# A change to a kernel

A Trainium2 kernel in raw Bass. Each change is traced through the code before it is run; then its result is given, and at the end why.

## The inputs

From the reference program:

~~~python
kernel_name = 'mk_adaln_d2_jaxref_r8_f4f94f'
~~~

The reference program's inputs, by name, type and shape:

~~~text
L0_attn_hidden_states: float32 [8, 512, 128]
L0_attn_Wq: float32 [128, 1024]
L0_attn_Wk: float32 [128, 256]
L0_attn_Wv: float32 [128, 256]
L0_attn_Wo: float32 [1024, 128]
L0_ffn_gate_w: float32 [8, 128]
L0_ffn_w1: float32 [8, 128, 512]
L0_ffn_w2: float32 [8, 512, 128]
L0_c: float32 [8, 128]
L0_wmod: float32 [128, 768]
L1_attn_w_q: float32 [128, 128]
L1_attn_w_k: float32 [128, 128]
L1_attn_w_v: float32 [128, 128]
L1_attn_w_o: float32 [128, 128]
L1_attn_rel_emb: float32 [65, 8]
L1_ffn_W1: float32 [8, 128, 512]
L1_ffn_b1: float32 [8, 512]
L1_ffn_W2: float32 [8, 512, 128]
L1_ffn_b2: float32 [8, 128]
L1_ffn_Wr: float32 [128, 8]
L1_ffn_br: float32 [8]
L1_c: float32 [8, 128]
L1_wmod: float32 [128, 768]
~~~

## The kernel

This version passes the check below. Parts that the changes do not touch are left out, as marked.

~~~python
from contextlib import ExitStack
import concourse.bass as bass
import numpy as np
# ... lines 4 to 9 stand in the diff
P = 128
B, S, D = 8, 512, 128
NT = S // P
# ... lines 13 to 19 left out
GRP = 4
E, F = 8, 512
FC = F // P
CAP = 2 * S // E
HALF = 4
# ... lines 25 to 28 left out
NU = H0 // GRP * NT
AUX, CTX = 6, 7
BACKS = 4
PARTS_K, PARTS_Q = (0, 0, 1, 1, 0, 2), (0, 1, 0, 1, 2, 0)
ROWS = HD1 * len(PARTS_K)
# ... lines 34 to 39 stand in the diff
        self.engine, self.seen = engine, {}
    def wait_ge(self, sem, value):
        if value > self.seen.get(sem.name, 0):
            self.engine.wait_ge(sem, value)
            self.seen[sem.name] = value
# ... lines 45 to 47 left out
    def mark(self, ins):
        self.n += 1
        ins.then_inc(self.sem, 1)
    def wait(self):
        self.waits.wait_ge(self.sem, self.n)
class Step:
    def __init__(self, kind, **of):
        self.kind = kind
        self.of = of
        self.aux = self.pool = self.n = None
# ... lines 58 to 60 left out
    def __init__(self, aux=0, pool=0):
        self.steps, self.aux, self.pool, self.count = [], aux, pool, {}
    def add(self, kind, aux=0, pool=0, **of):
        s = Step(kind, **of)
        s.aux, s.n = self.aux, self.count.get(kind, 0)
        self.aux += aux
        self.pool += pool
        s.pool = self.pool
        self.count[kind] = s.n + 1
        self.steps.append(s)
        return s
# ... lines 72 to 81 left out
def shape_constants():
# ... lines 83 to 85 left out
    out = {
# ... lines 87 to 90 left out
        "chunk_mask": (p[None, :] % CH == p[:, None] // HD1).astype(np.float32),
        "iota": np.tile(np.arange(P, dtype=np.float32), (P, 1)),
        "iota_col": p[:, None].astype(np.float32),
    }
# ... lines 95 to 100 stand in the diff
    return out
def band_index():
    i = np.arange(CH)[:, None]
    e = np.arange(BAND_W)[None, :] - BAND_E0
    return np.clip(e - i, -RMAX, 0) + RMAX
def build(nc, t, out):
    ctx = ExitStack()
    with ctx:
        def sb(name, shape, dt=F32):
            return ctx.enter_context(nc.sbuf_tensor(name, shape, dt))
        def semaphore(name):
            return ctx.enter_context(nc.semaphore(name))
        psum = ctx.enter_context(nc.psum_tensor("psum", [P, 8, BANK], F32))
        xT = sb("xT", [P, B * S])
        ffw = sb("ffw", [P, 2 * E * F])
        w1 = ffw[:, 0:E * F].rearrange("p (e f) -> p e f", e=E)
        w2 = ffw[:, E * F:2 * E * F].rearrange("p (e c d) -> p e c d", e=E, c=FC)
        arena = sb("arena", [P, ARENA])
        ident = sb("ident", [P, P])
        ident_bf = sb("ident_bf", [P, P], BF16)
        neg_ident = sb("neg_ident", [P, P], BF16)
        ones_bf = sb("ones_bf", [P, P], BF16)
# ... lines 123 to 125 left out
        mod = sb("mod", [P, 2, 6, B])
# ... lines 127 to 132 left out
        hT = sb("hT", [P, 2, S])
# ... lines 134 to 149 left out
        def carve(shape, restart=False):
            if restart:
                Arena.at = 0
            n = int(np.prod(shape))
            a = arena[:, Arena.at:Arena.at + n]
            Arena.at += n
            assert Arena.at <= ARENA, Arena.at
            names = "abcd"[:len(shape)]
            if len(shape) == 1:
                return a
            return a.rearrange(f"p ({' '.join(names)}) -> p {' '.join(names)}",
                               **{k: v for k, v in zip(names, shape)})
# ... lines 162 to 182 left out
        Arena.at = attention_at
# ... lines 184 to 196 left out
        Arena.at = tables_at
# ... lines 198 to 210 left out
        Arena.at = back_at
# ... lines 212 to 225 left out
        sc, gt, eq1, cum1, ex, rw0, rw1, top = (
            small[:, 2 * E + k * NT * E:2 * E + (k + 1) * NT * E].rearrange("p (n e) -> p n e", n=NT)
# ... lines 228 to 241 stand in the diff
            tok = xn1 if L else xn[:, b * NT:(b + 1) * NT, :]
            z = b % 2 if L else which == "f"
            return (tok, SC_A, SH_A, z) if which == "a" else (tok, SC_B, SH_B, z)
# ... lines 245 to 262 left out
        order = Order(pool=4)
        add = order.add
        st_of, centered, normed_h, tokened = {}, {}, {}, {}
        projected, rotated, value_of, out_of, routed, late_of = {}, {}, {}, {}, {}, {}
        cm_at, cm_counts = {}, {"v": 0, "a": 0}
# ... lines 268 to 274 stand in the diff
                L, what, b, i, z = (p[k] for k in ("L", "what", "b", "i", "z"))
# ... lines 276 to 297 left out
        def norm(L, which, b):
            normed_h[L, which, b] = add("norm", aux=1, L=L, which=which, b=b)
# ... lines 300 to 383 left out
        def spread_steps(side, steps, first, last):
            for k, f in enumerate(steps):
                side.setdefault(first + k * (last - first + 1) // len(steps), []).append(f)
# ... lines 387 to 393 left out
        side = {-1: first + [all_x, lambda: add("constant_parts", pool=3)]}
# ... lines 395 to 474 left out
        def qmask(a):
            qmask_of[a] = add("qmask", pool=GRP, a=a)
        def back1(b):
            back1_of[b] = add("back1", aux=1, b=b)
# ... lines 479 to 486 stand in the diff
                B * NU: [lambda: back1(B - 1), lambda: finish1(B - 1)]}
# ... lines 488 to 493 left out
        for a in range(2, B * NG):
            n = NT * (a - 2) + 2
            side.setdefault(n, []).append(lambda a=a: qmask(a))
# ... lines 497 to 532 stand in the diff
        v_constants = [s for s in order.steps if s.kind == "v_constants"][0]
# ... lines 534 to 547 stand in the diff
        aux_full, aux_drained, pool_done, dve_chain = (
            semaphore(n) for n in ("aux_full", "aux_drained", "pool_done", "dve_chain"))
        x_full, x_loaded, moments_ready, normed, rot_a, swapped, key_rest = (
            semaphore(n) for n in ("x_full", "x_loaded", "moments_ready", "normed", "rot_a", "swapped", "key_rest"))
        scored, colmax_dve, colmax_act, diag_ready, shifted, prob_ready, ctx_full, ctx_drained, recip, folded = (
            semaphore(n) for n in ("scored", "colmax_dve", "colmax_act", "diag_ready", "shifted", "prob_ready",
                                   "ctx_full", "ctx_drained", "recip", "folded"))
        colmax_ready = {"v": colmax_dve, "a": colmax_act}
        r_shift, r_exp, router_done, e_shift, e_exp, rw_ready = (
            semaphore(n) for n in ("r_shift", "r_exp", "router_done", "e_shift", "e_exp", "rw_ready"))
        split_cast, parts_cast, onehot_ready, gathered, xin_done, gate_full, gate_done = (
            semaphore(n) for n in ("split_cast", "parts_cast", "onehot_ready", "gathered", "xin_done", "gate_full",
                                   "gate_done"))
# ... lines 561 to 569 stand in the diff
            eng.wait_ge(meet, 5 * (s.n + 1))
        def stack_value(b):
            return 16 * 6 * (b // 2 + 1)
        def drained(s):
            return s.aux + 1
# ... lines 575 to 585 left out
        with nc.Block() as block:
            @block.sync
            def _(sp):
# ... lines 589 to 598 left out
                sp.dma_start(rope0, t["rope0"]).then_inc(d_w0, 16)
                sp.dma_start(wq, t["Wq"]).then_inc(d_w0, 16)
                sp.dma_start(wv, t["Wv"]).then_inc(d_w0, 16)
                sp.dma_start(causal_f, t["causal"]).then_inc(d_x, 16)
                sp.dma_start(xn[:, NT:B * NT, :], x_tok[:, NT:B * NT, :]).then_inc(d_x, 16)
                wo_src = t["Wo"].rearrange("(m half a c p) d -> m half p c a d", m=KV0 // 2, half=2, a=2, c=2)
                for m in range(KV0 // 2):
                    for half in range(2):
                        for c in range(2):
# ... lines 608 to 613 stand in the diff
                        if s.n == 0:
                            sp.dma_start(iota, t["iota"]).then_inc(d_iota, 16)
                            sp.dma_start(iota_col, t["iota_col"]).then_inc(d_iota, 16)
                            sp.dma_start(w1, t["L0_w1"].rearrange("e d f -> d e f")).then_inc(d_ff0, 16)
                            sp.dma_start(w2, t["L0_w2"].rearrange("e (c p) d -> p e c d", p=P)).then_inc(d_ff0, 16)
                            for dst, src in ((wq1, "w_qT"), (wk1, "w_kT"), (wv1, "w_vT"), (wo1, "w_oT"),
                                             (fold, "fold"), (rope1, "rope1"), (band, "band"),
                                             (chunk_mask, "chunk_mask")):
# ... lines 622 to 636 stand in the diff
                        w.wait_ge(pool_done, s.pool)
                        if what == "query":
                            sp.dma_start(q_dram[b], qf).then_inc(d_qf, 16)
                        sp.dma_start(parts_dram[b, which], part[:, which, :, :]).then_inc(d_parts[what], 16)
                        w.wait_ge(d_parts[what], 16 * (b + 1))
                        if b < 2:
                            w.wait_ge(y_done, 2 * E)
                        else:
                            w.wait_ge(scored, UNITS + (b - 1) * NU)
                        for r, pp in enumerate(parts_of):
                            row = 64 * (b % 2) + HD1 * r
                            sp.dma_start(stack[row:row + HD1, :, :],
                                         parts_dram[b, which, :, pp, :].rearrange("(h d) s -> d h s", h=H1)).then_inc(
                                             d_stack[b % 2][what], 16)
                    elif s.kind == "qload":
                        a = s["a"]
                        b, g = divmod(a, NG)
                        if a >= 2:
                            w.wait_ge(pool_done, qmask_of[a - 2].pool)
# ... lines 656 to 665 stand in the diff
            def _(pe):
                w = Waits(pe)
                def mm(o, lhsT, rhs, start, stop=True):
                    return pe.matmul(o, lhsT, rhs, start=start, stop=stop, skip_group_check=True)
                w.wait_ge(silu_ready, 1)
                w.wait_ge(d_const, CONST)
# ... lines 672 to 690 left out
                for s in order.steps:
# ... lines 692 to 948 left out
                    elif k == "finish1":
                        w.wait_ge(aux_drained, max(s.aux, drained(back1_of[s["b"]])))
                        mm(psum[:, AUX, :], wo1, ctx1T, True).then_inc(aux_full, 1)
                    elif k == "router1":
                        b = s["b"]
                        w.wait_ge(d_router, 48)
                        w.wait_ge(aux_drained, max(s.aux, drained(normed_h[1, "f", b])))
                        for n in range(NT):
# ... lines 957 to 1013 stand in the diff
                w.wait_ge(d_const, CONST)
                act.activation(mod_e[:, :, :], modc[:, :, :], ACT.Exp, scale=-1.0).then_inc(mod_exp, 1)
                for s in order.steps:
# ... lines 1017 to 1019 left out
                    elif k == "xload":
                        b = s["b"]
                        w.wait_ge(x_full, b + 1)
                        act.copy(xT[:, b * S:(b + 1) * S], psum[:, b % 4, :]).then_inc(x_loaded, 1)
# ... lines 1024 to 1029 stand in the diff
                        _, sc_row, sh_row, z = tokens_of(L, s["which"], b)
                        w.wait_ge(mod_ready, 1)
                        w.wait_ge(aux_full, s.aux + 1)
                        act.activation(hT[:, z, :], psum[:, AUX, :], ACT.Identity, scale=mod[:, L, sc_row, b:b + 1],
                                       bias=mod[:, L, sh_row, b:b + 1]).then_inc(aux_drained, 1)
# ... lines 1035 to 1107 left out
                    elif k == "gather":
                        b = s["b"]
                        for q in range(2):
                            w.wait_ge(gathered, 2 * b + q + 1)
                            act.activation(xin[:, 4 * q:4 * q + 4, b, :],
                                           psum[:, 2 * (b % 2) + q, :].rearrange("p (x c) -> p x c", x=4),
                                           ACT.Identity, scale=mod[:, 0, SC_B, b:b + 1],
                                           bias=mod[:, 0, SH_B, b:b + 1]).then_inc(xin_done, 1)
                    elif k == "up0":
                        r = s["r"]
# ... lines 1118 to 1144 stand in the diff
                chain = Chain(w, dve_chain)
                dve.memset(ones_bf[:, :], 1.0)
                w.wait_ge(d_const, CONST)
# ... lines 1148 to 1175 left out
                for s in order.steps:
# ... lines 1177 to 1352 left out
                    elif k == "slots":
                        r = s["r"]
                        w.wait_ge(d_iota, 32)
                        w.wait_ge(backed, r - 3)
                        w.wait_ge(slots_full, r + 1)
                        dve.tensor_scalar(back[:, r % BACKS, :], psum[:, r % 4, :], iota_col[:, 0:1], None,
                                          ALU.is_equal).then_inc(back_ready, 1)
                    elif k == "back" and s["x"] == E - 1:
                        b = s["b"]
                        cols = slice(b * S, (b + 1) * S)
# ... lines 1363 to 1368 stand in the diff
                        dve.tensor_tensor(v_head[:, s["b"] % 2, :, 0:HD1],
                                          psum[:, AUX, :].rearrange("p (a d) -> p a d", d=HD1),
                                          rel0_row.unsqueeze(1).to_broadcast([P, NT * H1, HD1]),
# ... lines 1372 to 1397 left out
                    elif k == "router1":
# ... lines 1399 to 1422 left out
                        dve.tensor_tensor(ex, sc, top[:, :, 0:1].to_broadcast([P, NT, E]), ALU.subtract).then_inc(
                            e_shift, 1)
                    elif k == "weights1":
# ... lines 1426 to 1428 left out
                        chain.mark(dve.tensor_tensor(ex, ex, gt, ALU.mult))
                        chain.wait()
# ... lines 1431 to 1461 stand in the diff
                chain = Chain(w, pool_done)
# ... lines 1463 to 1471 left out
                for s in order.steps:
# ... lines 1473 to 1566 left out
                    elif k == "before_gather":
# ... lines 1568 to 1575 left out
                        chain.mark(pool.tensor_tensor(parts[z][:, 2, :], tok, parts[z][:, 1, :], ALU.subtract))
# ... lines 1577 to 1583 stand in the diff
    a = {k: np.ascontiguousarray(v) for k, v in inputs.items()}
    arrays = {
        "x": a["L0_attn_hidden_states"], "Wq": a["L0_attn_Wq"], "Wk": a["L0_attn_Wk"], "Wv": a["L0_attn_Wv"],
        "Wo": a["L0_attn_Wo"], "gateT": a["L0_ffn_gate_w"].T, "L0_w1": a["L0_ffn_w1"], "L0_w2": a["L0_ffn_w2"],
        "L0_cT": a["L0_c"].T, "L0_wmod": a["L0_wmod"], "L1_cT": a["L1_c"].T, "L1_wmod": a["L1_wmod"],
# ... lines 1589 to 1596 stand in the diff
    nc = bacc.Bacc("TRN2", target_bir_lowering=False, num_devices=1)
# ... lines 1598 to 1606 left out
~~~

## The check

Each version is built for the chip and then run in the instruction-level simulator with its race detector on. The run must end, and the outputs must be finite and agree with the reference within bounds. A version can fail by a data race, a semaphore race, a deadlock, NaN or inf, wrong values, a read of memory that it has not written, or a refusal by the build. The simulator fills memory that was never written with NaN and refuses most reads of bytes that still belong to an earlier tile. The race detector takes semaphore waits and drains, with what follows from them, as order. Queue order serves between TensorE's matmuls and transposes, except in the row-tile case below; on another engine it does not order a compute instruction's write after an earlier compute instruction's read, whatever the distance. It also counts as data races, when nothing orders them, two engines on one PSUM bank and 32-partition quadrant, reads included; two matmuls from different row tiles of one tiling mode into one bank and quadrant; and two Pool instructions in which different Q7 cores both read or both write the same 16 partitions, the cores being counted from each operand's start partition. A wait on an engine's compute instruction covers its earlier compute instructions. Most reads of SBUF or PSUM bytes last written under another tensor's name are refused, padding included.

## Change 1, to the kernel above

~~~diff
--- before.py
+++ after.py
@@ -4,6 +4,7 @@
 from concourse import mybir
 F32 = mybir.dt.float32
 BF16 = mybir.dt.bfloat16
+U32 = mybir.dt.uint32
 ALU = mybir.AluOpType
 ACT = mybir.ActivationFunctionType
 AX = mybir.AxisListType
@@ -34,6 +35,13 @@
 SH_A, SC_A, GA_A, SH_B, SC_B, GA_B = range(6)
 QUAD = 32
 TABLES1 = QUAD + 2 * S + 4 * D + BAND_W + (NCH + 2) * P + P + 1 + HD1
+SLOTS = 256
+TILES = 2 * B * S // SLOTS + E - 1
+TILES_OF = B * S // SLOTS
+ROW = D + 4
+PACK = 2 * F + FC + D
+PACKS, SENT = 3, 4
+TABLE2 = NT * E + 2 * NT + TILES_OF + TILES
 ARENA = 27360
 class Waits:
     def __init__(self, engine):
@@ -95,6 +103,16 @@
     fold = np.zeros((P, QUAD), np.float32)
     fold[p, p % HD1] = 1.0
     out["fold"] = fold
+    out["before"] = (p[:, None] < p[None, :]).astype(np.float32)
+    n = np.arange(NT)
+    out["table2"] = np.concatenate([
+        np.tile(np.arange(E) * B * S + 1, (P, NT)),
+        (np.arange(2)[:, None] * B * S + n[None, :] * P).reshape(1, -1) + p[:, None],
+        np.tile(np.arange(TILES_OF) * SLOTS, (P, 1)),
+        np.tile(np.arange(TILES), (P, 1))], 1).astype(np.float32)
+    empty = np.zeros((SLOTS, ROW), np.uint32)
+    empty[:, D] = 2 * B * S
+    out["empty"] = empty.view(np.float32)
     keep = np.ones((P, NT * E), np.float32)
     keep[:, 0::E] = 0.0
     out["keep"] = keep
@@ -228,14 +246,50 @@
             for k in range(1, 9))
         rw = [rw0, rw1]
         ngt = small[:, 2 * E + 9 * NT * E:2 * E + 9 * NT * E + NT]
-        hid1 = carve([2, FC, S], restart=True)
-        acc = carve([2, NT, D])
-        b1 = carve([E, FC])
-        b2 = carve([D])
-        rwT = carve([2, S])
-        out_tok = carve([2, NT, D])
+        class Left:
+            at = 0
+        def leave(shape):
+            n = int(np.prod(shape))
+            a = ffw[:, Left.at:Left.at + n]
+            Left.at += n
+            assert Left.at <= 2 * E * F
+            names = "abcd"[:len(shape)]
+            if len(shape) == 1:
+                return a
+            return a.rearrange(f"p ({' '.join(names)}) -> p {' '.join(names)}",
+                               **{k: v for k, v in zip(names, shape)})
+        x_tokens = leave([B, NT, D])
+        gain = leave([B, D])
+        sent_row = leave([2, 2, NT, ROW])
+        table2 = leave([TABLE2])
+        first_row = table2[:, 0:NT * E].rearrange("p (n e) -> p n e", n=NT)
+        token_row = table2[:, NT * E:NT * E + 2 * NT].rearrange("p (k n) -> p k n", k=2)
+        full_tiles = table2[0:1, NT * E + 2 * NT:NT * E + 2 * NT + TILES_OF]
+        tile_no = table2[0:1, NT * E + 2 * NT + TILES_OF:]
+        earlier_f = leave([P])
+        earlier = leave([P // 2]).bitcast(BF16)
+        mask_bf = leave([NT * E // 2]).bitcast(BF16)
+        rank_base = leave([B + 1, E])
+        dest = leave([2, 2, NT]).bitcast(U32)
+        place, is_high, low_w = (leave([NT, E]) for _ in range(3))
+        high, low = leave([NT]), leave([NT])
+        pack = carve([PACKS, PACK], restart=True)
+        got = carve([SENT, SLOTS // P, ROW])
+        got_T = carve([2, SLOTS])
+        hid1 = carve([2, FC, SLOTS])
+        y_sum = carve([2, SLOTS // P, D])
+        y_out = carve([SENT, SLOTS // P, D])
+        both = carve([B, 2, NT, D])
+        more = carve([E, TILES_OF])[0:1]
+        tiles_of, tiles_to = carve([E])[0:1], carve([E])[0:1]
+        passed = carve([TILES, E])[0:1]
+        tile_expert, tile_first, tile_unit = (carve([TILES])[0:1] for _ in range(3))
+        expert_no, unit_no = carve([TILES]).bitcast(U32)[0:1], carve([TILES]).bitcast(U32)[0:1]
         parts_dram = nc.dram_tensor("qk_parts", (B, 2, P, 3, S), BF16, kind="Internal").ap()
         q_dram = nc.dram_tensor("q_rotated", (B, P, S), F32, kind="Internal").ap()
+        sent = nc.dram_tensor("sent", ((E + 1) * B * S, ROW), F32, kind="Internal").ap()
+        sent_tiles = sent.rearrange("(u r) c -> u r c", r=SLOTS)
+        y_dram = nc.dram_tensor("y_rows", (2 * B * S, D), F32, kind="Internal").ap()
         out_v = out.rearrange("b (n p) d -> p (b n) d", p=P)
         x_tok = t["x"].rearrange("b (n p) d -> p (b n) d", p=P)
         def tokens_of(L, which, b):
@@ -268,7 +322,7 @@
         units = []
         turned = {"n": 0, "pending": [], "last": [None, None]}
         sel_at, split_at, parts_at, h1_made, value1_of, expanded, finished = {}, {}, {}, {}, {}, {}, {}
-        gm_of, turn_of, back1_of, qmask_of = {}, {}, {}, {}
+        gm_of, turn_of, back1_of, qmask_of, hrow_of, rank_of, gains_of = {}, {}, {}, {}, {}, {}, {}
         def finish_rotations():
             while turned["pending"]:
                 p = turned["pending"].pop(0)
@@ -479,8 +533,15 @@
         def finish1(b):
             finished[b] = add("finish1", aux=1, b=b)
         def route2(b):
+            def hrow():
+                hrow_of[b] = add("hrow", aux=1, b=b)
+            def rank():
+                rank_of[b] = add("rank", aux=1, b=b)
             return [lambda: tokens(1, "f", b), lambda: stat(1, "f", b), lambda: center(1, "f", b),
-                    lambda: norm(1, "f", b), lambda: add("router1", aux=1, b=b), lambda: add("weights1", b=b)]
+                    lambda: norm(1, "f", b), lambda: add("router1", aux=1, b=b), lambda: add("weights1", b=b),
+                    hrow, rank, lambda: add("send", b=b)]
+        def gains(half):
+            gains_of[half] = add("gains", aux=1, half=half)
         NG = H1 // GRP
         side = {-1: [lambda: qload(0), lambda: qload(1), lambda: value1(0), lambda: qmask(0), lambda: qload(2),
                      lambda: qmask(1), lambda: qload(3)],
@@ -497,36 +558,15 @@
         for a in range(NG, B * NG):
             n = max(NT * (a - 4) + 2, (a // NG - 1) * NU + 8)
             side.setdefault(n, []).append(lambda a=a: qload(a))
-        spread_steps(side, route2(0), (B - 1) * NU + 4, (B - 1) * NU + 11)
+        for b in range(B - 1):
+            spread_steps(side, route2(b), (b + 1) * NU + 6, (b + 1) * NU + 14)
+        side.setdefault(9, []).append(lambda: gains(0))
+        side.setdefault(11, []).append(lambda: gains(1))
         order1 = [(g, i, k0) for g in range(H1 // GRP) for i, k0 in ((1, 4), (3, 0), (0, 4), (2, 0))]
         attention(1, order1, side, lambda: None)
         barrier()
-        def before2(b):
-            return route2(b) + [lambda: add("weightsT", aux=1, b=b), lambda: add("bias2", aux=1, b=b)]
-        def after2(b):
-            return [lambda: add("residual2", aux=1, b=b), lambda: add("store", b=b)]
-        side = {}
-        for b in range(B):
-            if b + 1 < B:
-                for k, f in enumerate(before2(b + 1)):
-                    side.setdefault(b * E + k, []).append(f)
-                for k, f in enumerate(after2(b)):
-                    side.setdefault((b + 1) * E + 1 + 2 * k, []).append(f)
-        for f in before2(0)[6:]:
+        for f in route2(B - 1):
             f()
-        add("up1", r=0)
-        for r in range(B * E):
-            if r + 1 < B * E:
-                add("up1", r=r + 1)
-            for f in side.get(r, []):
-                f()
-            add("down1", r=r)
-        for f in after2(B - 1):
-            f()
-        bias_of = {s["b"]: s for s in order.steps if s.kind == "bias2"}
-        weightsT_of = {s["b"]: s for s in order.steps if s.kind == "weightsT"}
-        residual_of = {s["b"]: s for s in order.steps if s.kind == "residual2"}
-        router1_of = {s["b"]: s for s in order.steps if s.kind == "router1"}
         by_n = {u["n"]: u for u in units}
         UNITS = B * NU
         constants_of = [s for s in order.steps if s.kind == "constant_parts"]
@@ -534,14 +574,23 @@
         late_n = {s["u"]["n"]: s.n for s in order.steps if s.kind == "late"}
         POOL_KINDS = ("constant_parts", "stat", "project", "rotated", "late", "split_prob", "before_gather",
                       "v_constants", "qmask")
-        d_const, d_x0, d_x, d_w0, d_wo, d_ff0, d_w1, d_ff1, d_iota, d_w2, d_router = (
-            semaphore(n) for n in ("d_const", "d_x0", "d_x", "d_w0", "d_wo", "d_ff0", "d_w1", "d_ff1", "d_iota",
-                                   "d_w2", "d_router"))
+        d_const, d_x0, d_x, d_w0, d_wo, d_ff0, d_w1, d_iota, d_router, d_fill, d_table2 = (
+            semaphore(n) for n in ("d_const", "d_x0", "d_x", "d_w0", "d_wo", "d_ff0", "d_w1", "d_iota",
+                                   "d_router", "d_fill", "d_table2"))
         d_parts = {w: semaphore(f"d_parts_{w}") for w in ("key", "query")}
         d_qf = semaphore("d_qf")
         d_qraw = [semaphore(f"d_qraw{z}") for z in range(2)]
         d_stack = [{w: semaphore(f"d_stack_{w}{z}") for w in ("key", "query")} for z in range(2)]
         d_out = [semaphore(f"d_out{b}") for b in range(B)]
+        d_sent = [semaphore(f"d_sent{z}") for z in range(2)]
+        d_pack = [semaphore(f"d_pack{z}") for z in range(PACKS)]
+        d_got = [semaphore(f"d_got{z}") for z in range(SENT)]
+        d_y = [semaphore(f"d_y{z}") for z in range(SENT)]
+        d_both = [semaphore(f"d_both{b}") for b in range(B)]
+        tables_ready, row_ready, tiles_ready = (semaphore(n) for n in ("tables_ready", "row_ready", "tiles_ready"))
+        turn2_full, got_ready, up2_full, hid2_done, down2_full, y2_drained, y2_ready, both_added, out_ready = (
+            semaphore(n) for n in ("turn2_full", "got_ready", "up2_full", "hid2_done", "down2_full", "y2_drained",
+                                   "y2_ready", "both_added", "out_ready"))
         meet = semaphore("meet")
         mod_exp, silu_ready, mod_full, mod_ready, consts_ready = (
             semaphore(n) for n in ("mod_exp", "silu_ready", "mod_full", "mod_ready", "consts_ready"))
@@ -561,9 +610,8 @@
         up_full, hid_done, down_full, y_done, slots_full, back_ready, backed, x1_ready = (
             semaphore(n) for n in ("up_full", "hid_done", "down_full", "y_done", "slots_full", "back_ready", "backed",
                                    "x1_ready"))
-        band_ready, band_full, band_done, out_full, out_copied, slots_chosen = (
-            semaphore(n) for n in ("band_ready", "band_full", "band_done", "out_full", "out_copied",
-                                   "slots_chosen"))
+        band_ready, band_full, band_done, slots_chosen = (
+            semaphore(n) for n in ("band_ready", "band_full", "band_done", "slots_chosen"))
         CONST, W0, XREST, WO, W1 = 16 * 5, 16 * 5, 16 * 2, 16 * 9, 16 * 9
         def meet_all(eng, s):
             eng.drain().then_inc(meet, 1)
@@ -608,6 +656,9 @@
                             sp.dma_start(wo[half * HD0:(half + 1) * HD0, 4 * m + 2 * c:4 * m + 2 * c + 2, :],
                                          wo_src[m, half, :, c]).then_inc(d_wo, 16)
                 sp.dma_start(gate, t["gateT"]).then_inc(d_wo, 16)
+                for e in range(E + 1):
+                    sp.dma_start(sent_tiles[e * TILES_OF:(e + 1) * TILES_OF],
+                                 t["empty"].unsqueeze(0).to_broadcast([TILES_OF, SLOTS, ROW])).then_inc(d_fill, 16)
                 for s in order.steps:
                     if s.kind == "barrier":
                         meet_all(sp, s)
@@ -622,15 +673,12 @@
                                 sp.dma_start(dst, t[src]).then_inc(d_w1, 16)
                             sp.dma_start(rel0_row, t["rel_emb"][0:1, :].partition_broadcast(P)).then_inc(d_w1, 16)
                         elif s.n == 1:
-                            sp.dma_start(w1, t["L1_W1"].rearrange("e d f -> d e f")).then_inc(d_ff1, 16)
-                            sp.dma_start(w2, t["L1_W2"].rearrange("e (c p) d -> p e c d", p=P)).then_inc(d_ff1, 16)
+                            sp.dma_start(table2, t["table2"]).then_inc(d_table2, 16)
+                            sp.dma_start(earlier_f, t["before"]).then_inc(d_table2, 16)
                             sp.dma_start(wr, t["Wr"]).then_inc(d_router, 16)
                             sp.dma_start(keep, t["keep"]).then_inc(d_router, 16)
                             sp.dma_start(br_row, t["br"].rearrange("(a e) -> a e", a=1).partition_broadcast(P)).then_inc(
                                 d_router, 16)
-                        else:
-                            sp.dma_start(b1, t["b1"]).then_inc(d_w2, 16)
-                            sp.dma_start(b2[0:E, :], t["b2"]).then_inc(d_w2, 16)
                     elif s.kind == "rotated" and s["L"]:
                         b, what = s["b"], s["what"]
                         which, parts_of, stack = ((0, PARTS_K, k_st) if what == "key" else (1, PARTS_Q, q_st))
@@ -656,10 +704,39 @@
                         w.wait_ge(d_qf, 16 * (b + 1))
                         for h in range(GRP):
                             sp.dma_start(qraw[:, a % 2, h, :], q_repeated(b, GRP * g + h)).then_inc(d_qraw[a % 2], 16)
-                    elif s.kind == "store":
-                        b = s["b"]
-                        w.wait_ge(out_copied, b + 1)
-                        sp.dma_start(out_v[:, b * NT:(b + 1) * NT, :], out_tok[:, b % 2, :, :]).then_inc(d_out[b], 16)
+                def load_pack(t2):
+                    e = sp.value_load(expert_no[:, t2:t2 + 1], min_val=0, max_val=E)
+                    w.wait_ge(y2_drained, t2 - PACKS + 1)
+                    sp.dma_start(pack[:, t2 % PACKS, :], t["pack"][bass.ds(e, 1), :, :].rearrange("a p c -> p (a c)")
+                                 ).then_inc(d_pack[t2 % PACKS], 16)
+                def load_rows(t2):
+                    u = sp.value_load(unit_no[:, t2:t2 + 1], min_val=0, max_val=(E + 1) * TILES_OF - 1)
+                    w.wait_ge(d_y[t2 % SENT], 16 * SLOTS // P * (t2 // SENT))
+                    sp.dma_start(got[:, t2 % SENT, :, :],
+                                 sent_tiles[bass.ds(u, 1), :, :].rearrange("a (s p) c -> p (a s) c", p=P)).then_inc(
+                                     d_got[t2 % SENT], 16)
+                w.wait_ge(tiles_ready, 1)
+                for t2 in range(PACKS):
+                    load_pack(t2)
+                for z in range(2):
+                    w.wait_ge(d_sent[z], 16 * 2 * NT * B // 2)
+                load_rows(0)
+                load_rows(1)
+                for t2 in range(TILES):
+                    if t2 + 2 < TILES:
+                        load_rows(t2 + 2)
+                    if t2 and t2 + PACKS - 1 < TILES:
+                        load_pack(t2 + PACKS - 1)
+                for z in range(SENT):
+                    w.wait_ge(d_y[z], 16 * SLOTS // P * len(range(z, TILES, SENT)))
+                for b in range(B):
+                    for k in range(2):
+                        rows = slice((k * B + b) * S, (k * B + b + 1) * S)
+                        sp.dma_start(both[:, b, k, :, :], y_dram[rows, :].rearrange("(n p) d -> p n d", p=P)).then_inc(
+                            d_both[b], 16)
+                for b in range(B):
+                    w.wait_ge(out_ready, b + 1)
+                    sp.dma_start(out_v[:, b * NT:(b + 1) * NT, :], both[:, b, 0, :, :]).then_inc(d_out[b], 16)
                 for b in range(B):
                     sp.wait_ge(d_out[b], 16)
             @block.tensor
@@ -957,57 +1034,64 @@
                             ins = mm(psum[:, AUX, n * E:(n + 1) * E], hT[:, b % 2, n * P:(n + 1) * P], wr,
                                      start=(n == 0))
                         ins.then_inc(aux_full, 1)
-                    elif k == "weightsT":
-                        b = s["b"]
-                        w.wait_ge(rw_ready, b + 1)
+                    elif k == "gains":
+                        w.wait_ge(mod_ready, 1)
                         w.wait_ge(aux_drained, s.aux)
+                        for q in range(4):
+                            b = 4 * s["half"] + q
+                            ins = mm(psum[:, AUX, q * P:(q + 1) * P],
+                                     mod[:, 1, GA_B, b:b + 1].to_broadcast([P, P]), ident[:, :], start=(q == 0))
+                        ins.then_inc(aux_full, 1)
+                    elif k == "hrow":
+                        b = s["b"]
+                        w.wait_ge(aux_drained, max(s.aux, drained(normed_h[1, "f", b])))
                         for n in range(NT):
-                            ins = pe.transpose(psum[0:E, AUX, n * P:(n + 1) * P], rw[b % 2][:, n, :], ident[:, :])
+                            ins = pe.transpose(psum[:, AUX, n * P:(n + 1) * P], hT[:, b % 2, n * P:(n + 1) * P],
+                                               ident[:, :])
                         ins.then_inc(aux_full, 1)
-                    elif k == "bias2":
-                        b = s["b"]
-                        w.wait_ge(d_w2, 32)
-                        w.wait_ge(aux_drained, max(s.aux, drained(weightsT_of[b])))
-                        for n in range(NT):
-                            ins = mm(psum[:, AUX, n * P:(n + 1) * P], rwT[0:E, b % 2, n * P:(n + 1) * P], b2[0:E, :],
-                                     start=(n == 0))
+                    elif k == "rank":
+                        w.wait_ge(tables_ready, 1)
+                        w.wait_ge(rw_ready, s["b"] + 1)
+                        w.wait_ge(aux_drained, s.aux)
+                        mm(psum[:, AUX, 0:NT * E], earlier, mask_bf, start=True)
+                        for n in range(1, NT + 1):
+                            ins = mm(psum[:, AUX, n * E:(NT + 1) * E], ones_bf[:, :], mask_bf[:, 0:(NT + 1 - n) * E],
+                                     False)
                         ins.then_inc(aux_full, 1)
-                    elif k == "up1":
-                        r = s["r"]
-                        b, x = divmod(r, E)
-                        w.wait_ge(d_ff1, 32)
-                        w.wait_ge(aux_drained, drained(normed_h[1, "f", b]))
-                        for c in range(FC):
-                            if r:
-                                w.wait_ge(hid_done, 2 * E * FC + FC * (r - 1) + c + 1)
-                            mm(psum[:, c, :], w1[:, x, c * P:(c + 1) * P], hT[:, b % 2, :], True).then_inc(up_full, 1)
-                    elif k == "down1":
-                        r = s["r"]
-                        b, x = divmod(r, E)
-                        z, ky = r % 2, 4 + r % 2
-                        if r >= 2:
-                            w.wait_ge(y_done, 2 * E + r - 1)
-                        for n in range(NT):
-                            for c in range(FC):
-                                w.wait_ge(hid_done, 2 * E * FC + FC * r + c + 1)
-                                ins = mm(psum[:, ky, n * P:(n + 1) * P], hid1[:, z, c, n * P:(n + 1) * P],
-                                         w2[:, x, c, :], start=(n == 0 and c == 0), stop=(c == FC - 1))
-                        ins.then_inc(down_full, 1)
-                    elif k == "residual2":
-                        b = s["b"]
-                        w.wait_ge(y_done, 2 * E + E * (b + 1))
-                        w.wait_ge(aux_drained, s.aux)
-                        for n in range(NT):
-                            ins = pe.transpose(psum[:, AUX, n * P:(n + 1) * P], acc[:, b % 2, n, :], ident[:, :])
-                        ins.then_inc(aux_full, 1)
-                    elif k == "store":
-                        b = s["b"]
-                        w.wait_ge(aux_drained, drained(residual_of[b]))
-                        w.wait_ge(out_copied, b)
-                        for n in range(NT):
-                            ins = pe.transpose(psum[:, 7, n * P:(n + 1) * P],
-                                               xT[:, b * S + n * P:b * S + (n + 1) * P], ident[:, :])
-                        ins.then_inc(out_full, 1)
+                def turn2(t2):
+                    w.wait_ge(d_got[t2 % SENT], 16 * (t2 // SENT + 1))
+                    w.wait_ge(got_ready, t2 - 1)
+                    for h in range(SLOTS // P):
+                        ins = pe.transpose(psum[:, 4 + t2 % 2, h * P:(h + 1) * P], got[:, t2 % SENT, h, 0:D],
+                                           ident[:, :])
+                    ins.then_inc(turn2_full, 1)
+                def up2(t2):
+                    w.wait_ge(d_pack[t2 % PACKS], 16 * (t2 // PACKS + 1))
+                    w.wait_ge(got_ready, t2 + 1)
+                    for h in range(FC // 2):
+                        w.wait_ge(hid2_done, FC * (t2 - 2) + 2 * h + 2)
+                        for c in (2 * h, 2 * h + 1):
+                            ins = mm(psum[:, 2 * (t2 % 2) + h, c % 2 * SLOTS:(c % 2 + 1) * SLOTS],
+                                     pack[:, t2 % PACKS, c * P:(c + 1) * P], got_T[:, t2 % 2, :], c % 2 == 0)
+                        ins.then_inc(up2_full, 1)
+                def down2(t2):
+                    w.wait_ge(y2_drained, t2 - 1)
+                    for c in range(FC):
+                        w.wait_ge(hid2_done, FC * t2 + c + 1)
+                        for h in range(SLOTS // P):
+                            ins = mm(psum[:, 6 + t2 % 2, h * P:(h + 1) * P], hid1[:, t2 % 2, c, h * P:(h + 1) * P],
+                                     pack[:, t2 % PACKS, F + c * D:F + (c + 1) * D], start=(c + h == 0),
+                                     stop=(c == FC - 1))
+                    ins.then_inc(down2_full, 1)
+                turn2(0)
+                turn2(1)
+                up2(0)
+                for t2 in range(TILES):
+                    if t2 + 2 < TILES:
+                        turn2(t2 + 2)
+                    if t2 + 1 < TILES:
+                        up2(t2 + 1)
+                    down2(t2)
             @block.scalar
             def _(act):
                 w = Waits(act)
@@ -1024,6 +1108,8 @@
                     elif k == "tokens":
                         tok, _, _, _ = tokens_of(s["L"], s["which"], s["b"])
                         w.wait_ge(aux_full, s.aux + 1)
+                        if s["L"] and s["which"] == "f":
+                            act.copy(x_tokens[:, s["b"], :, :], psum[:, AUX, :].rearrange("p (n d) -> p n d", n=NT))
                         act.copy(tok, psum[:, AUX, :].rearrange("p (n d) -> p n d", n=NT)).then_inc(aux_drained, 1)
                     elif k == "norm":
                         L, b = s["L"], s["b"]
@@ -1118,27 +1204,29 @@
                         for c in range(FC):
                             w.wait_ge(up_full, FC * r + c + 1)
                             act.activation(hid0[:, r % 2, c, :], psum[:, c, :], ACT.Gelu).then_inc(hid_done, 1)
-                    elif k == "up1":
-                        r = s["r"]
-                        w.wait_ge(d_w2, 32)
-                        for c in range(FC):
-                            w.wait_ge(up_full, 2 * E * FC + FC * r + c + 1)
-                            act.activation(hid1[:, r % 2, c, :], psum[:, c, :], ACT.Gelu_apprx_tanh,
-                                           bias=b1[:, r % E, c:c + 1]).then_inc(hid_done, 1)
                     elif k == "router1":
                         w.wait_ge(e_shift, s["b"] + 1)
                         act.activation(ex, ex, ACT.Exp).then_inc(e_exp, 1)
-                    elif k == "bias2":
+                    elif k == "gains":
                         w.wait_ge(aux_full, s.aux + 1)
-                        act.copy(acc[:, s["b"] % 2, :, :],
-                                 psum[:, AUX, :].rearrange("p (n d) -> p n d", n=NT)).then_inc(aux_drained, 1)
-                    elif k == "store":
-                        b = s["b"]
-                        if b >= 2:
-                            w.wait_ge(d_out[b - 2], 16)
-                        w.wait_ge(out_full, b + 1)
-                        act.copy(out_tok[:, b % 2, :, :],
-                                 psum[:, 7, :].rearrange("p (n d) -> p n d", n=NT)).then_inc(out_copied, 1)
+                        act.copy(gain[:, 4 * s["half"]:4 * s["half"] + 4, :],
+                                 psum[:, AUX, :].rearrange("p (b d) -> p b d", b=4)).then_inc(aux_drained, 1)
+                    elif k == "hrow":
+                        b = s["b"]
+                        w.wait_ge(d_sent[b % 2], 16 * 2 * NT * (b // 2))
+                        w.wait_ge(aux_full, s.aux + 1)
+                        for h in range(2):
+                            ins = act.copy(sent_row[:, b % 2, h, :, 0:D],
+                                           psum[:, AUX, :].rearrange("p (n d) -> p n d", n=NT))
+                        ins.then_inc(aux_drained, 1)
+                for t2 in range(TILES):
+                    w.wait_ge(down2_full, t2 - 1)
+                    for c in range(FC):
+                        w.wait_ge(up2_full, FC // 2 * t2 + c // 2 + 1)
+                        act.activation(hid1[:, t2 % 2, c, :],
+                                       psum[:, 2 * (t2 % 2) + c // 2, c % 2 * SLOTS:(c % 2 + 1) * SLOTS],
+                                       ACT.Gelu_apprx_tanh, bias=pack[:, t2 % PACKS, 2 * F + c:2 * F + c + 1]
+                                       ).then_inc(hid2_done, 1)
             @block.vector
             def _(dve):
                 w = Waits(dve)
@@ -1363,6 +1451,10 @@
                         w.wait_ge(backed, E * (b + 1))
                         dve.scalar_tensor_tensor(xT[:, cols], psum[:, 4 + b % 2, :], mod[:, 0, GA_B, b:b + 1], xT[:, cols],
                                                  ALU.mult, ALU.add).then_inc(x1_ready, 1)
+                    elif k == "v_constants":
+                        w.wait_ge(d_table2, 32)
+                        dve.tensor_copy(earlier, earlier_f)
+                        dve.memset(rank_base[:, 0, :], 0.0).then_inc(tables_ready, 1)
                     elif k == "value1":
                         w.wait_ge(pool_done, v_constants.pool)
                         w.wait_ge(aux_full, s.aux + 1)
@@ -1431,31 +1523,106 @@
                         chain.mark(dve.tensor_reduce(ngt, ex, AX.X, ALU.add))
                         chain.wait()
                         chain.mark(dve.reciprocal(ngt, ngt))
+                        if b:
+                            w.wait_ge(aux_full, rank_of[b - 1].aux + 1)
+                        dve.tensor_copy(mask_bf, gt.rearrange("p n e -> p (n e)"))
                         chain.wait()
                         dve.tensor_tensor(rw[b % 2], ex, ngt.unsqueeze(2).to_broadcast([P, NT, E]), ALU.mult).then_inc(
                             rw_ready, 1)
-                    elif k == "weightsT":
+                    elif k == "rank":
+                        b = s["b"]
+                        z = b % 2
+                        def over_e(a):
+                            return a.unsqueeze(2).to_broadcast([P, NT, E])
+                        w.wait_ge(d_sent[z], 16 * 2 * NT * (b // 2))
+                        w.wait_ge(tables_ready, 1)
+                        if b:
+                            w.wait_ge(aux_drained, drained(rank_of[b - 1]))
                         w.wait_ge(aux_full, s.aux + 1)
-                        dve.tensor_copy(rwT[0:E, s["b"] % 2, :], psum[0:E, AUX, :]).then_inc(aux_drained, 1)
-                    elif k == "down1":
-                        r = s["r"]
-                        b, x = divmod(r, E)
-                        if x == 0:
-                            w.wait_ge(aux_drained, drained(bias_of[b]))
-                        else:
-                            w.wait_ge(y_done, 2 * E + r)
-                        w.wait_ge(down_full, 2 * E + r + 1)
-                        for n in range(NT):
-                            ins = dve.scalar_tensor_tensor(acc[:, b % 2, n, :], psum[:, 4 + r % 2, n * P:(n + 1) * P],
-                                                           rw[b % 2][:, n, x:x + 1], acc[:, b % 2, n, :],
-                                                           ALU.mult, ALU.add)
-                        ins.then_inc(y_done, 1)
-                    elif k == "residual2":
-                        b = s["b"]
-                        cols = slice(b * S, (b + 1) * S)
-                        w.wait_ge(aux_full, s.aux + 1)
-                        dve.scalar_tensor_tensor(xT[:, cols], psum[:, AUX, :], mod[:, 1, GA_B, b:b + 1], xT[:, cols],
-                                                 ALU.mult, ALU.add).then_inc(aux_drained, 1)
+                        chain.wait()
+                        chain.mark(dve.tensor_tensor(place, psum[:, AUX, 0:NT * E].rearrange("p (n e) -> p n e", n=NT),
+                                                     rank_base[:, b, :].unsqueeze(1).to_broadcast([P, NT, E]), ALU.add))
+                        dve.tensor_tensor(rank_base[:, b + 1, :], psum[:, AUX, NT * E:(NT + 1) * E],
+                                          rank_base[:, b, :], ALU.add).then_inc(aux_drained, 1)
+                        chain.wait()
+                        chain.mark(dve.tensor_tensor(place, place, first_row, ALU.add))
+                        chain.wait()
+                        chain.mark(dve.tensor_tensor(place, place, gt, ALU.mult))
+                        chain.wait()
+                        chain.mark(dve.tensor_reduce(high, place, AX.X, ALU.max))
+                        chain.mark(dve.tensor_reduce(low, place, AX.X, ALU.add))
+                        chain.wait()
+                        chain.mark(dve.tensor_tensor(is_high, place, over_e(high), ALU.is_equal))
+                        chain.mark(dve.tensor_tensor(low, low, high, ALU.subtract))
+                        chain.wait()
+                        chain.mark(dve.tensor_tensor(is_high, is_high, rw[z], ALU.mult))
+                        chain.mark(dve.tensor_scalar(dest[:, z, 0, :], high, -1.0, None, ALU.add))
+                        chain.mark(dve.tensor_scalar(dest[:, z, 1, :], low, -1.0, None, ALU.add))
+                        chain.wait()
+                        chain.mark(dve.tensor_tensor(low_w, rw[z], is_high, ALU.subtract))
+                        chain.mark(dve.tensor_reduce(sent_row[:, z, 0, :, D + 1], is_high, AX.X, ALU.add))
+                        chain.wait()
+                        chain.mark(dve.tensor_reduce(sent_row[:, z, 1, :, D + 1], low_w, AX.X, ALU.add))
+                        dve.tensor_scalar(sent_row[:, z, :, :, :].bitcast(U32)[:, :, :, D], token_row, float(b * S), None,
+                                          ALU.add).then_inc(row_ready, 1)
+                        if b == B - 1:
+                            w.wait_ge(aux_drained, drained(s))
+                            chain.mark(dve.tensor_tensor(
+                                more, rank_base[0:1, B, :].unsqueeze(2).to_broadcast([1, E, TILES_OF]),
+                                full_tiles.unsqueeze(1).to_broadcast([1, E, TILES_OF]), ALU.is_gt))
+                            chain.wait()
+                            chain.mark(dve.tensor_reduce(tiles_of, more, AX.X, ALU.add))
+                            chain.mark(dve.memset(passed[:, 0, :], 1.0))
+                            chain.wait()
+                            chain.mark(dve.tensor_tensor_scan(tiles_to, passed[:, 0, :], tiles_of, 0.0, ALU.mult,
+                                                              ALU.add))
+                            chain.wait()
+                            chain.mark(dve.tensor_tensor(
+                                passed, tile_no.unsqueeze(2).to_broadcast([1, TILES, E]),
+                                tiles_to.unsqueeze(1).to_broadcast([1, TILES, E]), ALU.is_ge))
+                            chain.wait()
+                            chain.mark(dve.tensor_reduce(tile_expert, passed, AX.X, ALU.add))
+                            chain.wait()
+                            chain.mark(dve.tensor_tensor(passed, passed,
+                                                         tiles_of.unsqueeze(1).to_broadcast([1, TILES, E]), ALU.mult))
+                            chain.mark(dve.tensor_copy(expert_no, tile_expert))
+                            chain.wait()
+                            chain.mark(dve.tensor_reduce(tile_first, passed, AX.X, ALU.add))
+                            chain.wait()
+                            chain.mark(dve.scalar_tensor_tensor(tile_unit, tile_expert, float(TILES_OF), tile_no,
+                                                                ALU.mult, ALU.add))
+                            chain.wait()
+                            dve.tensor_tensor(unit_no, tile_unit, tile_first, ALU.subtract).then_inc(tiles_ready, 1)
+                def rows_T(t2):
+                    w.wait_ge(turn2_full, t2 + 1)
+                    w.wait_ge(up2_full, FC // 2 * (t2 - 1))
+                    dve.tensor_copy(got_T[:, t2 % 2, :], psum[:, 4 + t2 % 2, 0:SLOTS]).then_inc(got_ready, 1)
+                rows_T(0)
+                rows_T(1)
+                for t2 in range(TILES):
+                    z = t2 % SENT
+                    if t2 + 2 < TILES:
+                        rows_T(t2 + 2)
+                    w.wait_ge(down2_full, t2 + 1)
+                    w.wait_ge(y2_ready, t2 - 1)
+                    dve.tensor_tensor(y_sum[:, t2 % 2, :, :],
+                                      psum[:, 6 + t2 % 2, 0:SLOTS].rearrange("p (s d) -> p s d", d=D),
+                                      pack[:, t2 % PACKS, 2 * F + FC:PACK].unsqueeze(1).to_broadcast(
+                                          [P, SLOTS // P, D]), ALU.add).then_inc(y2_drained, 1)
+                    w.wait_ge(y2_drained, t2 + 1)
+                    w.wait_ge(d_y[z], 16 * SLOTS // P * (t2 // SENT))
+                    for h in range(SLOTS // P):
+                        ins = dve.tensor_scalar(y_out[:, z, h, :], y_sum[:, t2 % 2, h, :], got[:, z, h, D + 1:D + 2],
+                                                None, ALU.mult)
+                    ins.then_inc(y2_ready, 1)
+                for b in range(B):
+                    w.wait_ge(aux_drained, drained(gains_of[b // 4]))
+                    w.wait_ge(both_added, b + 1)
+                    chain.mark(dve.tensor_tensor(both[:, b, 0, :, :], both[:, b, 0, :, :],
+                                                 gain[:, b, :].unsqueeze(1).to_broadcast([P, NT, D]), ALU.mult))
+                    chain.wait()
+                    dve.tensor_tensor(both[:, b, 0, :, :], both[:, b, 0, :, :], x_tokens[:, b, :, :],
+                                      ALU.add).then_inc(out_ready, 1)
             @block.gpsimd
             def _(pool):
                 w = Waits(pool)
@@ -1577,7 +1744,29 @@
                     elif k == "v_constants":
                         chain.wait()
                         chain.mark(pool.memset(v_head[:, :, :, :].rearrange("p a b c -> p (a b c)"), 1.0))
+                    elif k == "send":
+                        b = s["b"]
+                        w.wait_ge(d_fill, 16 * (E + 1))
+                        w.wait_ge(aux_drained, drained(hrow_of[b]))
+                        w.wait_ge(row_ready, b + 1)
+                        for h in range(2):
+                            for n in range(NT):
+                                pool.indirect_dma_start(
+                                    sent, bass.IndirectOffsetOnAxis(ap=dest[:, b % 2, h, n:n + 1], axis=0),
+                                    sent_row[:, b % 2, h, n, :], None).then_inc(d_sent[b % 2], 16)
                     assert chain.n == s.pool or k not in POOL_KINDS, (k, chain.n, s.pool)
+                for t2 in range(TILES):
+                    z = t2 % SENT
+                    w.wait_ge(y2_ready, t2 + 1)
+                    for h in range(SLOTS // P):
+                        pool.indirect_dma_start(
+                            y_dram, bass.IndirectOffsetOnAxis(ap=got[:, z, h, D:D + 1].bitcast(U32), axis=0),
+                            y_out[:, z, h, :], None, bounds_check=2 * B * S - 1, oob_is_err=False).then_inc(
+                                d_y[z], 16)
+                for b in range(B):
+                    w.wait_ge(d_both[b], 32)
+                    pool.tensor_tensor(both[:, b, 0, :, :], both[:, b, 0, :, :], both[:, b, 1, :, :],
+                                       ALU.add).then_inc(both_added, 1)
 def kernel(**inputs):
     import concourse.bacc as bacc
     from concourse.bass_utils import run_bass_kernel_spmd
@@ -1589,8 +1778,10 @@
         "w_qT": a["L1_attn_w_q"].T, "w_kT": a["L1_attn_w_k"].T, "w_vT": a["L1_attn_w_v"].T,
         "w_oT": a["L1_attn_w_o"].T, "rel_emb": a["L1_attn_rel_emb"],
         "band": a["L1_attn_rel_emb"][band_index()].transpose(0, 2, 1).reshape(P, BAND_W),
-        "L1_W1": a["L1_ffn_W1"], "b1": a["L1_ffn_b1"].reshape(E, FC, P).transpose(2, 0, 1),
-        "L1_W2": a["L1_ffn_W2"], "b2": a["L1_ffn_b2"],
+        "pack": np.concatenate([
+            a["L1_ffn_W1"], a["L1_ffn_W2"].reshape(E, FC, P, D).transpose(0, 2, 1, 3).reshape(E, P, F),
+            a["L1_ffn_b1"].reshape(E, FC, P).transpose(0, 2, 1),
+            np.broadcast_to(a["L1_ffn_b2"][:, None, :], (E, P, D))], 2)[[*range(E), E - 1]],
         "Wr": a["L1_ffn_Wr"], "br": a["L1_ffn_br"],
     }
     arrays.update(shape_constants())
~~~

### Trace

1. Hunks in order.
- `U32`; constants: SLOTS 256, TILES 39, TILES_OF 16, ROW 132, PACK 1156, PACKS 3, SENT 4, TABLE2 95.
- Host tables `before`, `table2`, `empty` (column 128 holds 8192).
- New `ffw` views through `leave` (`x_tokens` to `low`); new arena carve (`pack` to `unit_no`); DRAM `sent`, `y_dram`.
- `route2` gains `hrow`, `rank`, `send`; `gains` at 9 and 11; `route2(0..6)` inside attention 1, `route2(7)` after the barrier.
- Semaphores: `d_ff1`, `d_w2`, `out_full`, `out_copied` go; about 33 come.
- SP: nine `d_fill` DMAs, table loads, `load_pack`, `load_rows`, `both`, stores.
- PE: `gains`, `hrow`, `rank` on AUX (bank 6); `turn2` banks 4/5, `up2` banks 0 to 3, `down2` banks 6/7.
- ACT: `x_tokens` copy, `gains`, `hrow`, Gelu loop.
- DVE: table cast, `mask_bf`, `rank`, tile loop, final sums.
- Pool: `send` scatter, `y_dram` scatter, adds. Host `pack`.

2. Space. `leave`: 4096+1024+2112+95+128+64+16+72+16+96+8 = 7727 words, 30908 bytes of 32768. Arena: 3468+1056+512+2048+512+1024+8192+128+16+312+117+78 = 17463 of 27360. Offsets count fp32 words, so the bitcasts are aligned. Table width 32+8+16+39 = 95 matches TABLE2.

3. `ffw` reuse. Do layer-0 readers of `w1`, `w2` end first? The table DMAs are issued in the `s.n == 1` barrier branch after `meet_all(sp, s)`; the other writers come after that barrier. The tensor name stays `ffw`.

4. `x_tokens`. The unmarked copy precedes the `tok` copy that raises `aux_drained`; a wait on the later instruction covers it. DVE reads it in the final loop after waiting `drained(s)` of rank 7, a count above every `tokens` drain. Covered.

5. `rank` on PE. The first matmul (`start=True`) writes columns 0:32 and clears bank 6's bits. n=1 writes 8:40 from mask 0:32; n=4 writes 32:40 from mask 0:8. Column block m gains the totals of blocks below m; block 4 is overwritten at n=1, then accumulates all four totals. `mask_bf` is written before the `rw_ready` instruction, and rewritten only after `aux_full >= rank_of[b - 1].aux + 1`. Whether `gt` is exactly two ones per token is set in left-out lines.

6. `rank` on DVE. `place` = rank + e·4096 + 1 on the two chosen experts; `high`, `low` minus 1 give unique rows below 8·4096, exact in fp32. Is `place` rewritten over an unordered read from batch b−1? `chain.wait()` before the write covers all marks, batch b−1's last being the `low_w` reduce. `dest` and `sent_row` wait `d_sent[z] >= 128·(b//2)`: b=2 needs 128, the eight DMAs of b=0; b=2's own sends need `row_ready`, so no foreign increment fills it. ACT `hrow` has the same wait, and Pool waits `drained(hrow_of[b])` and `row_ready`.

7. `send` source. `sent_row[:, b % 2, h, n, :]` reads all ROW = 132 columns. Writers: ACT 0:128, DVE column 128 (`[:, :, :, D]`) and 129 (`D + 1`). Columns 130 and 131 are never written by the new code. Is that an unwritten read? `sent_row` spans `ffw` words 5120 to 7232, inside `w2` (4096 to 8192), filled by the `L0_w2` DMA under the name `ffw`. Finite stale weights travel along and no consumer uses them. Closed.

8. Tile tables at b=7. `more`, `tiles_of`, `passed` and the rest lie in the arena; `route2(B - 1)` follows `barrier()`. Counts of 1024 each give `tiles_of` 4, `tiles_to` 4..32. t2=5: expert 1, first 4, unit 16+5−4 = 17. t2=38: expert 8, unit 128+38−32 = 134 ≤ 143, in the ninth, empty region; the host `pack` has nine entries. The sum of ceilings is at most 32+7 = 39. `passed` is rewritten after `chain.wait()` each time. SP reads after `tiles_ready`.

9. `pack` against `route2(7)`. `pack` overlays the arena from word 0 and loads after `tiles_ready`, which follows rank 7 on PE and, by PE order, `hrow` and `router1`. Pool's `send` reads only `ffw`. Where `small`, `xn1` sit is left out; the small tables at words 16812 upward are written after their chain waits. `sent` reads wait `d_sent[z] >= 512`, all 32 DMAs, which follow `d_fill` 144.

10. `got` ring. `load_rows(4)` waits `d_y[0] >= 32`, both scatters of tile 0, which follow `y2_ready` 1, hence DVE's weight read and, through `down2_full`, PE's transposes. SP order: rows 0,1,2,3, pack 3 (`y2_drained` 1), rows 4. Tile 0 needs only rows 0..2 and packs 0,1. At t2=20 SP loads rows 22 after tile 18 and pack 22 after `y2_drained` 20; PE's `down2(19)` needs rows 21 and pack 20, both issued earlier. No cycle. `d_got`, `d_pack` have one DMA in flight per slot.

11. PSUM. `turn2(2)` on bank 4 waits `got_ready` 1. `up2(2)`, h=0, bank 0 waits `hid2_done` 2, the Gelus of tile 0 on that bank; h=1 waits 4. ACT reads a bank after `up2_full` for both halves. `down2(2)` waits `y2_drained` 1. `down2(0)` writes bank 6 = AUX: the last AUX readers are rank 7's DVE reads, ordered through `tiles_ready`, `d_got`, `turn2`; ACT's `hrow` read precedes PE's `rank` by `aux_drained`. In `down2` one `start` clears the bank; h=1 at c=0 overwrites on clear bits, as the Trainium skill, PSUM — Partial Sum Buffer, allows for disjoint columns.

12. SBUF rings. `got_T` for t2=2 waits `up2_full` 2 (all of `up2(0)`). `hid1` at t2=2 waits `down2_full` 1. `y_sum` at t2=2 waits `y2_ready` 1; its read waits `y2_drained`. `y_out` waits `d_y[z]`. Pack reuse: `y2_drained` t2−2 covers PE, ACT bias reads (via `hid2_done`) and the DVE add.

13. Deadlock on DVE? Iteration 0: `rows_T(2)` needs `turn2_full` 3 and `up2_full` 2; PE issues `up2(0)` then `turn2(2)`, both needing only `got_ready` 1 from DVE. At t2=38 no prefetch remains.

14. `y_dram`. Every row k·4096+b·512+n·128+p is written once; empty slots carry 8192, over `bounds_check`, and are dropped. Successive indirect scatters name the same DRAM tensor without waits between them; actual rows are disjoint. How the detector bounds an indirect destination, the Trainium skill does not say. Final waits: slots 0..2 have 10 tiles (320), slot 3 has 9 (288).

15. Tail. Pool adds wait `d_both[b]` 32; both inputs start at partition 0 on distinct `b`, so no core crosses. `gain`: the broadcast lhsT times `ident` puts `mod[d]` in column d on all partitions; four disjoint blocks, one `start`. `tokens`, `router1` waits on `xn1`, `ex`, `hT` under the new schedule are partly in left-out lines; AUX steps serialise them.

16. Weighing. No printed line gives a certain fault. The riskiest access is the full-row `send` scatter into `sent` beside other scatters and the `d_fill` writes: `w.wait_ge(d_fill, 16 * (E + 1))` orders the fill, unique `dest` rows separate the scatters, and the `w2` load covers the padding. Residual risk is a reported race or a build refusal of a new operand. The forecast is a pass.

Verdict before the run: it passes the check (chance of passing: 57 in 100).

### Result

The version passed the check. It also gave the right result on a Trainium2 chip.

## Why change 1 passed

A near version failed with a data race:

~~~text
PsumBankConflict: PSUM bank conflict (core 0): Activation READ(psum) and the earlier PE WRITE(psum) both use PSUM bank 0, partitions 0-31, and nothing orders them: the earlier instruction is PE instruction #10516 and engine Activation is only synchronized with PE instructions through #10515.
Prior Instruction I-14129 :  PE Matmult out=[dt.float32@psum_set+256:[[4096, 128], [1, 256]]] in=[dt.float32@arena_set+4524:[[27360, 128], [1, 256]], dt.float32@arena_set+128:[[27360, 128], [1, 128]]] start_tensor_calc=True stop_tensor_calc=True tile_size=(128, 128) tile_position=(0, 0)  update:S[up2_full]++1
[cut]
~~~

From that version to this one (the hunks that bear on the fault; 3 others are left out):

~~~diff
--- before.py
+++ after.py
@@ -1069,8 +1069,10 @@
                     w.wait_ge(d_pack[t2 % PACKS], 16 * (t2 // PACKS + 1))
                     w.wait_ge(got_ready, t2 + 1)
-                    for c in range(FC):
-                        w.wait_ge(hid2_done, FC * (t2 - 2) + c + 1)
-                        mm(psum[:, 2 * (t2 % 2) + c // 2, c % 2 * SLOTS:(c % 2 + 1) * SLOTS],
-                           pack[:, t2 % PACKS, c * P:(c + 1) * P], got_T[:, t2 % 2, :], True).then_inc(up2_full, 1)
+                    for h in range(FC // 2):
+                        w.wait_ge(hid2_done, FC * (t2 - 2) + 2 * h + 2)
+                        for c in (2 * h, 2 * h + 1):
+                            ins = mm(psum[:, 2 * (t2 % 2) + h, c % 2 * SLOTS:(c % 2 + 1) * SLOTS],
+                                     pack[:, t2 % PACKS, c * P:(c + 1) * P], got_T[:, t2 % 2, :], c % 2 == 0)
+                        ins.then_inc(up2_full, 1)
                 def down2(t2):
                     w.wait_ge(y2_drained, t2 - 1)
@@ -1221,5 +1223,5 @@
                     w.wait_ge(down2_full, t2 - 1)
                     for c in range(FC):
-                        w.wait_ge(up2_full, FC * t2 + c + 1)
+                        w.wait_ge(up2_full, FC // 2 * t2 + c // 2 + 1)
                         act.activation(hid1[:, t2 % 2, c, :],
                                        psum[:, 2 * (t2 % 2) + c // 2, c % 2 * SLOTS:(c % 2 + 1) * SLOTS],
@@ -1594,5 +1596,5 @@
                 def rows_T(t2):
                     w.wait_ge(turn2_full, t2 + 1)
-                    w.wait_ge(up2_full, FC * (t2 - 1))
+                    w.wait_ge(up2_full, FC // 2 * (t2 - 1))
                     dve.tensor_copy(got_T[:, t2 % 2, :], psum[:, 4 + t2 % 2, 0:SLOTS]).then_inc(got_ready, 1)
                 rows_T(0)
~~~

The delicate place is `up2`, where two 256-column outputs share one PSUM bank: chunks c=0,1 go into bank `2 * (t2 % 2)`, chunks c=2,3 into the next. The rule, from the Trainium skill, PSUM — Partial Sum Buffer, and repeated by the message, is that two engines may not use one bank and quadrant unordered, even at disjoint columns.

The near version raised `up2_full` after every matmul, and ScalarE waited `FC * t2 + c + 1`. At t2=0, c=0 that is 1, so the Gelu read of columns 0:256 of bank 0 was ordered only after the first matmul. The message names the second: PE #10516, `psum_set+256`, with Activation synchronized only through #10515.

The passing version puts `ins.then_inc(up2_full, 1)` after both matmuls of a bank and waits `FC // 2 * t2 + c // 2 + 1`: values 1, 1, 2, 2 at t2=0. The reverse direction is closed by `hid2_done >= FC * (t2 - 2) + 2 * h + 2`, which is 2 at t2=2, h=0, both Gelu reads of bank 0. `rows_T` is rescaled to `FC // 2 * (t2 - 1)`.

By the same page such a collision raises `PSUM_COLLISION` and corrupts reads on trn2; no chip run of the near version is shown.

The trace in hindsight. Step 11 decided it: "ACT reads a bank after `up2_full` for both halves", with the `hid2_done` values 2 and 4. Step 16 ranked the `send` scatter as riskiest instead of this bank sharing.

The figures of step 2 stand: `ffw` holds `2 * E * F` = 8192 words, 32768 bytes, and the views take 7727 words, 30908 bytes. Step 1 undercounts the new semaphores with "about 33 come": the diff adds 35.

Steps 5, 9 and 15 rested on left-out lines (`gt`, the place of `small` and `xn1`, some of the `tokens` and `router1` waits). The pass settles those, the indirect-destination doubt of step 14 and the build doubt of step 16 for the check; the chip run gave the right result.

To carry over. When a change packs two matmul outputs into one PSUM bank and quadrant, check that the reader's wait proves the last matmul there complete, as an increment on that matmul or on a later matmul or transpose does, and that the next matmul there is ordered after all reads of that bank and quadrant; disjoint columns give no protection.
